# A change to a kernel

A Trainium2 kernel in raw Bass. Each change is traced through the code before it is run; then its result is given, and at the end why.

## The inputs

From the reference program:

~~~python
kernel_name = 'mk_perceiver_d2_seqx_r2_3db88a'
~~~

The reference program's inputs, by name, type and shape:

~~~text
x: float32 [4, 128, 512]
ctx_1024: float32 [4, 2048, 512]
mask_BxSxS2_bk1: bool [4, 128, 2048]
L0_xattn_Wq: float32 [512, 512]
L0_xattn_bq: float32 [512]
L0_xattn_Wk: float32 [512, 512]
L0_xattn_bk: float32 [512]
L0_xattn_Wv: float32 [512, 512]
L0_xattn_bv: float32 [512]
L0_xattn_scale: float32 [1, 1, 512]
L0_attn_Wq: float32 [512, 128]
L0_attn_bq: float32 [128]
L0_attn_Wk: float32 [512, 128]
L0_attn_bk: float32 [128]
L0_attn_Wv: float32 [512, 128]
L0_attn_bv: float32 [128]
L0_attn_Wg: float32 [512, 128]
L0_attn_bg: float32 [128]
L0_attn_Wo: float32 [128, 512]
L0_attn_bo: float32 [512]
L0_ffn_w1: float32 [512, 2048]
L0_ffn_b1: float32 [2048]
L0_ffn_w2: float32 [2048, 512]
L0_ffn_b2: float32 [512]
L1_xattn_Wq: float32 [512, 512]
L1_xattn_Wk: float32 [512, 512]
L1_xattn_Wv: float32 [512, 512]
L1_xattn_Wo: float32 [512, 512]
L1_attn_wq: float32 [1024, 512]
L1_attn_wk: float32 [1024, 512]
L1_attn_wv: float32 [1024, 512]
L1_attn_wo: float32 [512, 1024]
L1_ffn_gate_w: float32 [8, 512]
L1_ffn_w1: float32 [8, 512, 1408]
L1_ffn_w2: float32 [8, 1408, 512]
L1_ffn_w3: float32 [8, 512, 1408]
~~~

## The kernel

This version passes the check below. Parts that the changes do not touch are left out, as marked.

~~~python
from contextlib import ExitStack
import numpy as np
import concourse.bass as bass
from concourse import mybir
ALU = mybir.AluOpType
ACT = mybir.ActivationFunctionType
AX = mybir.AxisListType
F32 = mybir.dt.float32
F32R = mybir.dt.float32r
I32 = mybir.dt.int32
BF16 = mybir.dt.bfloat16
U8 = mybir.dt.uint8
NB = 4
MASKED = -float(2.0 ** 100)
NEG = -3.0e38
class Plan:
    def __init__(self, nc, ctx):
# ... lines 18 to 21 left out
        self.count = {}
        self.seen = {}
    def sem(self, name):
        if name not in self.sems:
            self.sems[name] = self.ctx.enter_context(self.nc.semaphore("s_" + name))
            self.count[name] = 0
    def tick(self, name, ins, by=1):
        self.sem(name)
        ins.then_inc(self.sems[name], by)
        self.count[name] += by
        return (name, self.count[name])
    def need(self, eng, *toks):
        for t in toks:
            if t is None:
                continue
            if isinstance(t, list):
                self.need(eng, *t)
                continue
            if self.seen.get((eng, t[0]), 0) < t[1]:
                self.eng[eng].wait_ge(self.sems[t[0]], t[1])
                self.seen[(eng, t[0])] = t[1]
    def dma(self, eng, name, dst, src):
        return self.tick(name, self.eng[eng].dma_start(dst, src), 16)
def build(nc, I, out, D, stop=99):
    ctx = ExitStack()
    with ctx:
        ctx.enter_context(nc.allow_low_precision(reason="f32r halves of a float32 split"))
        P = Plan(nc, ctx)
        need, tick, dma = P.need, P.tick, P.dma
        pe, act, dve, pool = nc.tensor, nc.scalar, nc.vector, nc.gpsimd
        base = (nc.sbuf_base + 127) // 128 * 128
        low = [base]
        def keep(name, shape, dt=F32):
            n = int(np.prod(shape[1:])) * (2 if dt == BF16 else 4)
            t = nc.alloc_sbuf_tensor_at(name, shape, dt, offset=low[0])
            low[0] += (n + 63) // 64 * 64
            return t
        class Region:
            def __init__(self, at):
                self.at = at
            def __call__(self, name, shape, dt=F32):
                n = int(np.prod(shape[1:])) * (2 if dt == BF16 else 4)
                t = nc.alloc_sbuf_tensor_at(name, shape, dt, offset=self.at)
                self.at += (n + 63) // 64 * 64
                assert self.at <= nc.sbuf_usable_end, (name, self.at)
                return t
        bank = [ctx.enter_context(nc.psum_tensor(f"bank{i}", [128, 512], F32)) for i in range(8)]
        free = [None] * 8
        def f(ap):
            return ap.bitcast(F32)
        def mm3(o, a, b, start, stop, skip=False):
            (ah, al), (bh, bl) = a, b
            pe.matmul(o, ah, bh, start=start, stop=False, skip_group_check=skip)
            pe.matmul(o, ah, bl, start=False, stop=False, skip_group_check=skip)
            return pe.matmul(o, al, bh, start=False, stop=stop, skip_group_check=skip)
        X = keep("X", [128, 4, 512])
        yt_at = low[0]
        YT = keep("YT", [128, 4, 512])
# ... lines 80 to 85 stand in the diff
        BNS = keep("BNS", [128, 4, 6])
        MV = keep("MV", [128, 4, 2])
        yn_at = low[0]
        YN = keep("YN", [128, 2, 512])
        fixed = low[0]
        x_tok = [None] * 4
        yt_readers = []
        st = {"yn": [None, None]}
        def norm_rate(b):
# ... lines 95 to 99 left out
            t = tick("dve", dve.tensor_scalar(SM[:, b:b + 1], MV[:, b, 1:2], 1e-5, None, ALU.add))
            need("act", t)
            return tick("act", act.activation(SM[:, 4 + b:5 + b], SM[:, b:b + 1], ACT.Sqrt))
        def norm_rows(b, t):
            need("dve", t)
            t = tick("dve", dve.reciprocal(SM[:, 8 + b:9 + b], SM[:, 4 + b:5 + b]))
            need("dve", t, st["yn"][b % 2])
            return tick("dve", dve.tensor_scalar(YN[:, b % 2, :], X[:, b, :], MV[:, b, 0:1], SM[:, 8 + b:9 + b],
                                                 ALU.subtract, ALU.mult))
        def norm_turn(b, t, bk, high=None):
            need("pe", t, t_c, free[bk])
            for c in range(4):
                m = pe.transpose(bank[bk][:, 128 * c:128 * c + 128], YN[:, b % 2, 128 * c:128 * c + 128], IDN[:])
            t = tick("pe", m)
            st["yn"][b % 2] = t
            need("act", t, *yt_readers)
            cs, o = slice(128 * b, 128 * b + 128), bank[bk][:].rearrange("p (c t) -> p c t", c=4)
            t = tick("act", act.copy((YT if high is None else high)[:, :, cs], o))
            if high is not None:
                need("dve", t, *yt_readers)
                t = tick("dve", dve.tensor_tensor(YTL[:, :, cs], o, f(high[:, :, cs]), ALU.subtract))
            free[bk] = t
            return t
        def layernorm(b, bk=None):
            return norm_turn(b, norm_rows(b, norm_rate(b)), b % 2 if bk is None else bk)
        def layernorm_all(bg, high=None):
# ... lines 126 to 129 left out
            for b in range(4):
                t_y.append(norm_turn(b, t_n[b], b % 2, high))
# ... lines 132 to 135 left out
        R = Region(fixed)
# ... lines 137 to 156 left out
        FA = R("FA", [128, NF + 1, 512])
        FB = R("FB", [128, NF + 1, 512])
        FH = R("FH", [128, NF, 512], F32R)
        FL = R("FL", [128, NF, 512], F32R)
# ... lines 161 to 168 left out
        RR = R("RR", [128, 72])
        QK = R("QK", [128, 3, 16])
        G = Region(nc.sbuf_usable_end // 64 * 64 - 29568)
# ... lines 172 to 193 left out
        sel2f = YN[:, 0, 0:128]
        t_sel = dma("sp", "ldsel", sel2f, I["sel2"])
        dma("sp", "ldx", IDN[:], I["idn"])
# ... lines 197 to 203 left out
        dma("sp", "ldw2", ONES[:], I["ones"])
# ... lines 205 to 207 left out
        for dst, k in ((GWT, "gw"), (GWO, "gwo"), (GBO, "gbo"), (GBV, "gbv"), (GB, "gb"), (GMI, "gm")):
            t_gw = dma("sp", "ldgw", dst[:], I[k])
        def bias_rows(dst, src, tmph, add):
            if add:
                t = tick("dve", dve.tensor_scalar(src, src, add, None, ALU.add))
# ... lines 213 to 217 left out
            t = tick("dve", dve.tensor_scalar(src, src, R01[:, 1:2], None, ALU.mult))
            need("dve", t)
            t = tick("dve", dve.scalar_tensor_tensor(out=dst, in0=f(tmph), scalar=R01[:, 0:1], in1=src,
                                                     op0=ALU.mult, op1=ALU.add))
# ... lines 222 to 224 left out
        t = tick("dve", dve.tensor_scalar(FB[:, 0], INV[:], -1.0, None, ALU.mult))
# ... lines 226 to 232 left out
        t = tick("dve", dve.tensor_scalar(FB[:, 0], FB[:, 1], 1.0, None, ALU.add))
# ... lines 234 to 239 left out
        st["yn"][0] = t_sel2
        need("dve", t_ln)
        t = tick("dve", dve.tensor_scalar(FB[:, 0], FB[:, 0], -1.0, None, ALU.add))
        need("dve", t)
        t = tick("dve", dve.scalar_tensor_tensor(out=KS, in0=FB[:, 0], scalar=0.0, in1=KS,
                                                 op0=ALU.is_equal, op1=ALU.add))
        need("dve", t)
        t = tick("dve", dve.scalar_tensor_tensor(out=FB[:, 0], in0=FB[:, 0], scalar=0.0, in1=FB[:, 0],
                                                 op0=ALU.is_equal, op1=ALU.add))
# ... lines 249 to 257 left out
        t = tick("dve", dve.tensor_tensor(FB[:, 0], FB[:, 0], FB[:, 1], ALU.mult))
        need("dve", t)
        t = tick("dve", dve.tensor_tensor(FB[:, 0], FB[:, 0], KS, ALU.mult))
        need("dve", t)
        t = tick("dve", dve.scalar_tensor_tensor(out=INV[:], in0=INV[:], scalar=0.0, in1=FB[:, 0],
                                                 op0=ALU.max, op1=ALU.add))
# ... lines 264 to 270 left out
        class Feature:
            def __init__(self, i, bk, t_mm):
# ... lines 273 to 275 left out
                t = tick("dve", dve.scalar_tensor_tensor(out=FA[:, s], in0=bank[bk][:], scalar=1e-6, in1=INV[:],
                                                         op0=ALU.max, op1=ALU.mult))
# ... lines 278 to 280 left out
            def cube(self):
                i, s = self.i, self.s
                need("dve", self.t_f2)
                t_f3 = tick("dve", dve.tensor_tensor(FA[:, s], FA[:, s], FB[:, s], ALU.mult))
# ... lines 285 to 287 left out
            def ratio(self):
# ... lines 289 to 292 left out
                t = tick("dve", dve.tensor_tensor(S2[:, i:i + 1], S2[:, i:i + 1], S1[:, i:i + 1], ALU.mult))
# ... lines 294 to 296 left out
        def q_side(b):
            t = norm_rows(b, norm_rate(b))
            yield
            t_yt = norm_turn(b, t, 2)
            yield
# ... lines 302 to 358 left out
        def scale_tile(F):
            i, s = F.i, F.i % NF
            need("act", F.t_r, *fh_free[s])
            t_hi = tick("act", act.activation(FH[:, s], FA[:, s], ACT.Copy, scale=RR[:, i:i + 1]))
            need("dve", t_hi, *fh_free[s])
            t_lo = tick("dve", dve.scalar_tensor_tensor(out=FL[:, s], in0=FA[:, s], scalar=RR[:, i:i + 1],
# ... lines 365 to 392 left out
        def finish_l0(b, t_kv):
# ... lines 394 to 419 left out
            t_o = tick("pe", m)
# ... lines 421 to 434 left out
            h16 = lambda ap: ap.rearrange("p (h d) -> p h d", h=16)
# ... lines 436 to 482 left out
        KDH, KDL, VD = D["kh"], D["kl"], D["v"]
# ... lines 484 to 503 left out
        def kv_batch(b):
            for g in range(8 * b, 8 * b + 8):
# ... lines 506 to 510 left out
                for c in range(2):
# ... lines 512 to 514 left out
                    for half in range(2):
                        cs = slice(256 * c + 128 * half, 256 * c + 128 * half + 128)
# ... lines 517 to 528 left out
                    rows, cols = slice(256 * c, 256 * c + 256), slice(256 * (g % 8), 256 * (g % 8) + 256)
# ... lines 530 to 534 left out
                for r in range(2):
# ... lines 536 to 538 left out
                    for k in range(4):
                        cs = slice(128 * r, 128 * r + 128)
# ... lines 541 to 561 left out
                    yield
            kv_done[b] = [bgs["kw"][0], bgs["kw"][1], bgs["vw"]]
        bgen = [None]
        def bg(n=1):
            for _ in range(n):
                if bgen[0] is not None and next(bgen[0], "end") == "end":
                    bgen[0] = None
        def bg_rest():
            while bgen[0] is not None:
# ... lines 571 to 573 left out
        for i in range(64 + 3):
            if i < 16 and i % 4 == 0:
                side.append(q_side(i // 4))
# ... lines 577 to 588 left out
            if 0 <= i - 3 < 64:
                t_kv = kvtile(F[i - 3])
                if (i - 3) % 16 == 15:
                    side.append(finish_l0((i - 3) // 16, t_kv))
# ... lines 593 to 601 left out
            if i == 64 and stop > 1:
# ... lines 603 to 605 left out
                bgen[0] = kv_batch(0)
# ... lines 607 to 617 left out
        bgs["wv"] = split_weights(WVT, WVS[:], [t_v1, x_tok[3], ("pe", P.count["pe"])])
# ... lines 619 to 628 left out
        for j, bk in enumerate((0, 1, 4)):
            need("pe", free[bk])
            for k in range(4):
                m = pe.matmul(bank[bk][:], GWT[:, j, k, :], YT[:, k, :], start=(k == 0), stop=(k == 3))
            t_p.append(tick("pe", m))
        need("pe", free[5])
        for b in range(4):
            for k in range(4):
                m = pe.matmul(bank[5][:, 128 * b:128 * b + 128], YT[:, k, 128 * b:128 * b + 128], GWT[:, 3, k, :],
# ... lines 638 to 642 left out
        free[1] = t_k
        need("act", t_p[2])
        t_g = tick("act", act.activation(GT0[:], bank[4][:], ACT.Sigmoid, bias=GB[:, 2:3]))
        free[4] = t_g
        need("dve", t_p[0])
        t_qq = tick("dve", dve.tensor_scalar(GQ[:], bank[0][:], GB[:, 0:1], None, ALU.add))
        free[0] = t_qq
# ... lines 650 to 652 left out
        t_v = tick("dve", dve.tensor_tensor(GV[:], b4(bank[5][:]), GBV[:].unsqueeze(1).broadcast_to([128, 4, 128]),
                                            ALU.add))
        free[5] = t_v
        need("dve", t_g, t_qq)
        t_qa = tick("dve", dve.tensor_tensor(GQA[:], GQ[:], GT0[:], ALU.mult))
# ... lines 658 to 660 left out
        for lev in range(-1, 7):
# ... lines 662 to 664 left out
            for b in range(4):
                bs = slice(128 * b, 128 * b + 128)
# ... lines 667 to 669 left out
            t_pt = tick("dve", dve.copy_predicated(b4(GP[:]), GM[:, lev + 1, :].unsqueeze(1).broadcast_to([128, 4, 128]),
                                                   b4(bank[bk][:])))
            free[bk] = t_pt
            if 0 <= lev < 6:
                sz = 1 << lev
                n = 512 // sz // 2
                src, dst = tt[lev % 2], tt[(lev + 1) % 2]
                tv = src[:, 0:2 * n].rearrange("p (n two) -> p n two", two=2)
                qv = GQA[:].rearrange("p (n two s) -> p n two s", two=2, s=sz)
                kv = GK[:].rearrange("p (n two s) -> p n two s", two=2, s=sz)
                need("dve", t_tt, t_qa, t_kb)
                t_qa = tick("dve", dve.tensor_tensor(qv[:, :, 1, :], qv[:, :, 1, :],
                                                     tv[:, :, 0].unsqueeze(2).broadcast_to([128, n, sz]), ALU.mult))
                t_kb = tick("dve", dve.tensor_tensor(kv[:, :, 0, :], kv[:, :, 0, :],
                                                     tv[:, :, 1].unsqueeze(2).broadcast_to([128, n, sz]), ALU.mult))
                t_tt = tick("dve", dve.tensor_tensor(dst[:, 0:n], tv[:, :, 0], tv[:, :, 1], ALU.mult))
            bg(2)
        need("pe", t_pt, t_v, free[0])
        for b in range(4):
            bs = slice(128 * b, 128 * b + 128)
# ... lines 690 to 693 left out
        free[0] = t
        bg(2)
        need("pe", t)
        for b in range(4):
# ... lines 698 to 700 left out
            t = tick("dve", dve.tensor_tensor(X[:, b, :], X[:, b, :], bank[4 + b][:], ALU.add))
            free[4 + b] = t
            need("dve", t)
            x_tok[b] = tick("dve", dve.tensor_tensor(X[:, b, :], X[:, b, :], GBO[:], ALU.add))
        WT = Region(g_at)
# ... lines 706 to 710 left out
        def finish_at(n):
# ... lines 712 to 717 left out
            need("sp", t, *so_far(), *[(k, v) for k, v in P.count.items() if k.startswith(("kw", "vw", "qd"))])
# ... lines 719 to 721 left out
        YTH = Region(wq_at)("YTH", [128, 4, 512], F32R)
        HTL = Region(wq_at + 8192)("HTL", [128, 2, 512], F32R)
# ... lines 724 to 743 left out
        for j in range(17):
# ... lines 745 to 762 left out
            if j >= 1:
# ... lines 764 to 766 left out
                for b in range(4):
                    bs = slice(128 * b, 128 * b + 128)
# ... lines 769 to 771 left out
        for b in range(4):
            need("dve", t_y, x_tok[b])
            t = tick("dve", dve.tensor_tensor(X[:, b, :], X[:, b, :], bank[4 + b][:], ALU.add))
            free[4 + b] = t
            need("dve", t)
            x_tok[b] = tick("dve", dve.tensor_tensor(X[:, b, :], X[:, b, :], B2R[:], ALU.add))
        if finish_at(3):
# ... lines 779 to 786 stand in the diff
        al = Region(at_t)
        QH = al("QH", [128, 4, 512], F32R)
        QL = al("QL", [128, 4, 512], F32R)
        NP = 4
        PTH = A("PTH", [128, NP, 512], F32R)
        PTL = A("PTL", [128, NP, 512], F32R)
        assert A.at <= g_at
        A = Region(wq_at)
        MASK = A("MASK", [128, 2, 2048], BF16)
# ... lines 796 to 805 stand in the diff
            need(e, *fg)
        t_yt = layernorm_all(bg)
        bg(2)
        need("pe", t_wa, t_wq, *t_yt)
        for c in range(4):
            bk = c % 2
            need("pe", free[bk])
            for k in range(4):
                m = pe.matmul(bank[bk][:], WQ1[:, k, 128 * c:128 * c + 128], YT[:, k, :],
                              start=(k == 0), stop=(k == 3))
            t = tick("pe", m)
            need("act", t)
            t1 = tick("act", act.copy(QH[:, c], bank[bk][:]))
            need("dve", t1)
            t2 = free[bk] = tick("dve", dve.tensor_tensor(QL[:, c], bank[bk][:], f(QH[:, c]), ALU.subtract))
            bg(1)
# ... lines 822 to 835 stand in the diff
        tt_free = [[t_qd] * 4 for _ in range(4)]
        pt_free = [None] * 4
        sb_n = 0
        tb_n = 0
        mask_free = [None, None]
        mu_free = None
        t_mk = {}
        t_qs = {}
        def load_qs(b, half):
            hs = slice(8 * half, 8 * half + 8)
            need("sp", t_qd, qs_free[half])
            dma("sp", f"ldqs{half}", f(QS[0:32, hs]), q_dram("qh", b)[:, hs])
            dma("sp", f"ldqs{half}", f(QS[32:64, hs]), q_dram("qh", b)[:, hs])
            t_qs[(b, half)] = dma("sp", f"ldqs{half}", f(QS[64:96, hs]), q_dram("ql", b)[:, hs])
        def load_vg(g):
            if g < 32:
                b, h = g // 8, 2 * (g % 8)
                while kv_done[b] is None:
# ... lines 854 to 857 left out
        def load_head(n):
            if n >= 64:
                return
            b, h = n // 16, n % 16
            if h == 0:
                while kv_done[b] is None:
                    bg()
                need("sp", *kv_done[b])
# ... lines 866 to 879 stand in the diff
            nonlocal sb_n
            n, kc = g // 4, g % 4
# ... lines 882 to 894 stand in the diff
                1.0, NEG, ALU.add, ALU.max, MX[:, n % 4, kc:kc + 1]))
# ... lines 896 to 902 stand in the diff
                    load_qs(b + 1, h // 8)
            if h == 15:
                mask_free[b % 2] = t2
                if b < 2:
                    load_mask(b + 2)
            need("dve", t2)
            t = tick("dve", dve.tensor_reduce(MX[:, n % 4, 4:5], MX[:, n % 4, 0:4], AX.X, ALU.max))
            need("dve", t)
            t = tick("dve", dve.tensor_scalar(MX[:, n % 4, 5:6], MX[:, n % 4, 4:5], -SC1, None, ALU.mult))
            t_m[n] = t
        def exp_chunk(g):
            n, kc = g // 4, g % 4
            if n >= 64:
                return
            b, h, sl, cs = n // 16, n % 16, n % 4, slice(512 * kc, 512 * kc + 512)
            need("act", t_m[n])
            t_e[(n, kc)] = tick("act", act.activation(TT[:, sl, cs], TT[:, sl, cs], ACT.Exp, bias=MX[:, n % 4, 5:6],
                                                      scale=SC1, accum_out=SUM[:, b % 2, h, kc:kc + 1]))
        t_ots = [None]
        ots_free = [None]
        t_ev = {}
        def turn_piece(g):
            nonlocal tb_n
            p, pc = g // 8, g % 8
            bk, q = 5 + tb_n % 2, g % NP
            tb_n += 1
            need("pe", t_e[(2 * p, pc // 2)], t_e[(2 * p + 1, pc // 2)], t_c, free[bk])
            for j in range(4):
                kt, n = 2 * pc + j // 2, 2 * p + j % 2
                m = pe.transpose(bank[bk][:, 128 * j:128 * j + 128], TT[:, n % 4, 128 * kt:128 * kt + 128], IDN[:])
# ... lines 933 to 940 left out
        def value_piece(g):
            p, pc, q = g // 8, g % 8, g % NP
            hp = p % 8
            if pc == 0:
                vbank[0] = 7 if bgen[0] is not None or p % 2 else 3
            vb = vbank[0]
            need("pe", t_ev[g], free[vb], t_vl[p])
            for j in range(2):
                kt = 2 * pc + j
                v = VG[:, p % 2, kt, :]
                js = slice(256 * j, 256 * j + 256)
# ... lines 952 to 958 left out
            need("act", t, ots_free[0])
            need("dve", t, ots_free[0])
            t1 = tick("act", act.copy(OTS[0:64, hp, :], bank[vb][0:64, 0:128]))
            t2 = tick("dve", dve.tensor_copy(OTS[64:128, hp, :], bank[vb][64:128, 128:256]))
            free[vb] = t_ots[0] = [t1, t2]
            if hp == 7:
                closing.append(close_batch(p // 8))
        closing = []
        vbank = [7]
        def close_batch(b):
            nonlocal tb_n
            yield
            need("dve", t_e[(16 * b + 15, 3)])
            t_rs = tick("dve", dve.tensor_reduce(RS[:], SUM[:, b % 2], AX.X, ALU.add))
# ... lines 973 to 1007 stand in the diff
        R = Region(fixed)
        WA = R("WA", [128, 3, 4, 1024])
        WO2 = R("WO2", [128, 8, 512])
        RC = R("RC", [128, 2, 64])
        CM = R("CM", [128, 128])
        assert R.at <= B1.at
        next_loads = [(WA[:, w, k], I["wqkv"][:, w, k]) for w in range(3) for k in range(4)]
        next_loads += [(WO2[:, 2 * j:2 * j + 2], I["wo2"][:, 2 * j:2 * j + 2]) for j in range(4)]
        next_loads += [(RC[:], I["rope"]), (CM[:], I["causal"])]
        pt_free = [None] * NP
# ... lines 1018 to 1025 stand in the diff
        bg(6)
        for g in range(12):
            score_chunk(g)
            if g >= 4:
                exp_chunk(g - 4)
            if g in (4, 8):
                load_vg(g // 4 - 1)
            bg(1)
        for g in range(256 + 2):
            if g < 256:
                turn_piece(g)
                score_chunk(g + 12)
                exp_chunk(g + 8)
            if g >= 2:
                if closing and next(closing[0], "end") == "end":
                    closing.pop()
                if g % 8 == 2:
                    bg(1)
# ... lines 1044 to 1050 stand in the diff
                t_wb = dma("sp", "ldb", *next_loads.pop(0))
        for _ in closing.pop():
            pass
        assert not next_loads
        yt_readers[:] = [ots_free[0], t_mk[3]]
        if finish_at(4):
            return
        RT = R("RT", [128, 2, 2, 512])
        QR = R("QR", [128, 2, 1024])
        KR = R("KR", [128, 2, 1024])
        VV = R("VV", [128, 2, 1024])
        QT2 = R("QT2", [128, 8, 128])
        KT2 = R("KT2", [128, 8, 128])
        T2 = R("T2", [128, 16, 128])
# ... lines 1065 to 1067 left out
        M2 = R("M2", [128, 4, 16])
# ... lines 1069 to 1071 left out
        TP = Region(io_at)
        IO = TP("IO", [128, 128])
        SLOT = TP("SLOT", [128, 4])
        TRI = TP("TRI", [128, 128])
        GAT = TP("GAT", [128, 4, 8])
        TIE = TP("TIE", [128, 8, 8])
        SCO = TP("SCO", [128, 4, 8])
# ... lines 1079 to 1085 left out
        over = Region(fixed)
        EW += [over(f"EW{j}", [128, 2048]) for j in range(2, 10)]
        NE = len(EW)
        GTILES = [4] * 8 + [3]
        GWIDTH = [512] * 4 + [384] * 2 + [512] * 3
        GAT0 = [sum(t * w for t, w in zip(GTILES[:g], GWIDTH)) for g in range(9)]
        t_ew = {}
        def load_group(q, *toks):
            if q < 72:
                e, g = divmod(q, 9)
# ... lines 1096 to 1102 stand in the diff
        t_yt = [None] * 4
        need("pe", t_wb)
        need("dve", t_wb)
        pr_n = 0
        rt_free = [None, None]
        qr_free = [None, None]
        kr_free = [None, None]
        vv_free = [None, None]
        t_qr, t_kr, t_vv = {}, {}, {}
        def project(b, w):
# ... lines 1113 to 1115 left out
            for n in range(2):
# ... lines 1117 to 1119 left out
                for k in range(4):
                    m = pe.matmul(bank[bk][:], YT[:, k, 128 * b:128 * b + 128], WA[:, w, k, 512 * n:512 * n + 512],
                                  start=(k == 0), stop=(k == 3))
                t = tick("pe", m)
                if w == 2:
# ... lines 1125 to 1127 left out
                    yield
# ... lines 1129 to 1133 left out
                tick("dve", dve.tensor_tensor(ta, ps, RC[:, 0].unsqueeze(1).broadcast_to([128, 8, 64]), ALU.mult))
                tick("dve", dve.tensor_tensor(tb[:, :, 0:32], ps[:, :, 32:64],
                                              RC[:, 1, 0:32].unsqueeze(1).broadcast_to([128, 8, 32]), ALU.mult))
                t = free[bk] = tick("dve", dve.tensor_tensor(tb[:, :, 32:64], ps[:, :, 0:32],
                                                             RC[:, 1, 32:64].unsqueeze(1).broadcast_to([128, 8, 32]),
                                                             ALU.mult))
                dst, fr, tk = ((QR, qr_free, t_qr), (KR, kr_free, t_kr))[w]
                need("pool", t, fr[s])
                t = tick("pool", pool.tensor_tensor(dst[:, s, 512 * n:512 * n + 512], RT[:, pr_n % 2, 0],
                                                    RT[:, pr_n % 2, 1], ALU.add))
                rt_free[pr_n % 2] = tk[b] = t
                yt_readers[:] = [("pe", P.count["pe"])]
                yield
        tr_n = 0
        def turn(dst, src, blocks, t_src, t_dst_free, engs):
# ... lines 1149 to 1151 left out
            for j0 in range(0, blocks, 4):
# ... lines 1153 to 1155 left out
                for j in range(4):
                    m = pe.transpose(bank[bk][:, 128 * j:128 * j + 128], src(j0 + j), IDN[:])
# ... lines 1158 to 1160 left out
                t = free[bk] = tick(e, (dve.tensor_copy if e == "dve" else act.copy)(dst(j0), bank[bk][:].rearrange("p (a b) -> p a b", a=4)))
                t_last.append(t)
            return t_last, t_pe
        t_sc, t_avb, t_wo = None, None, None
        def route(b):
            t_y = layernorm(b)
            need("act", ("dve", P.count["dve"]))
            t = tick("act", act.copy(XLH[:, b], YN[:, b % 2]))
            need("dve", t)
            t = tick("dve", dve.tensor_tensor(XLL[:, b], YN[:, b % 2], f(XLH[:, b]), ALU.subtract))
            st["yn"][b % 2] = [st["yn"][b % 2], t]
            yield
            need("pe", t_ec, t_y, free[7])
            need("dve", t_ec)
            for k in range(4):
                m = pe.matmul(bank[7][:, 0:8], YT[:, k, 128 * b:128 * b + 128], GAT[:, k, :],
# ... lines 1177 to 1182 left out
            yield
# ... lines 1184 to 1186 left out
            t = tick("dve", dve.tensor_reduce(SM2[:, 4 + b:5 + b], SCO[:, b], AX.X, ALU.add))
# ... lines 1188 to 1190 left out
            t = tick("dve", dve.tensor_scalar(SCO[:, b], SCO[:, b], SM2[:, 4 + b:5 + b], None, ALU.mult))
# ... lines 1192 to 1196 left out
            own = SCO[:, b, :].unsqueeze(2).broadcast_to([128, 8, 8])
            oth = SCO[:, b, :].unsqueeze(1).broadcast_to([128, 8, 8])
            tick("dve", dve.tensor_tensor(cmp[0], oth, own, ALU.is_gt))
            t = tick("dve", dve.tensor_tensor(cmp[1], oth, own, ALU.is_equal))
            need("dve", t)
            t = tick("dve", dve.tensor_tensor(cmp[1], cmp[1], TIE[:], ALU.mult))
            need("dve", t)
            t = tick("dve", dve.tensor_tensor(cmp[0], cmp[0], cmp[1], ALU.add))
            need("dve", t)
            t = tick("dve", dve.tensor_reduce(IND[:, b, :], cmp[0], AX.X, ALU.add))
            need("dve", t)
            t_ind[b] = tick("dve", dve.tensor_scalar(IND[:, b, :], IND[:, b, :], 1.5, None, ALU.is_lt))
        t_ind = [None] * 4
        def attend(b, fill):
            nonlocal t_sc, t_avb, t_wo
            s = b % 2
            tq, qr_free[s] = turn(lambda j: QT2[:, j:j + 4, :], lambda j: QR[:, s, 128 * j:128 * j + 128], 8,
                                  t_qr[b], t_sc, ["act"])
            tk, kr_free[s] = turn(lambda j: KT2[:, j:j + 4, :], lambda j: KR[:, s, 128 * j:128 * j + 128], 8,
# ... lines 1216 to 1239 stand in the diff
            need("act", t)
            for h in range(16):
                t = tick("act", act.activation(T2[:, h, :], T2[:, h, :], ACT.Exp, bias=M2[:, 1, h:h + 1], scale=0.125,
                                               accum_out=M2[:, 2, h:h + 1]))
            fill("x", 2)
            tp, t_avb = turn(lambda j: P2[:, j:j + 4, :], lambda j: T2[:, j, :], 16, t, None, ["act", "dve"])
            need("dve", t)
            t_rs = tick("dve", dve.reciprocal(M2[:, 3, :], M2[:, 2, :]))
# ... lines 1248 to 1256 left out
            need("dve", t, t_rs)
            for n in range(2):
                t = free[4 + n] = tick("dve", dve.tensor_tensor(
                    O2[:, 512 * n:512 * n + 512].rearrange("p (h d) -> p h d", h=8),
                    bank[4 + n][:].rearrange("p (h d) -> p h d", h=8),
                    M2[:, 3, 8 * n:8 * n + 8].unsqueeze(2).broadcast_to([128, 8, 64]), ALU.mult))
# ... lines 1263 to 1270 left out
            x_tok[b] = free[6] = tick("dve", dve.tensor_tensor(X[:, b, :], X[:, b, :], bank[6][:], ALU.add))
# ... lines 1272 to 1275 left out
        def attend_all(b):
            values = project(b, 2)
            others = (y for w in range(2) for y in project(b + 1, w)) if b < 3 else iter(())
            def fill(kind, n=1):
# ... lines 1280 to 1285 left out
                if routing[0] is not None:
# ... lines 1287 to 1294 left out
            if routing[0] is not None:
# ... lines 1296 to 1308 left out
        R = Region(fixed + 8 * 8192)
        NR = 4
        WS = R("WS", [128, NR, 2, 1024], F32R)
        lo = Region(yt_at)
        HTH = [lo("HTH_0", [128, 11, 128], F32R), R("HTH_1", [128, 11, 128], F32R)]
        GS = [lo("GS0", [128, 4, 128], F32R), R("GS1", [128, 4, 128], F32R)]
        SELE = Region(yn_at)("SELE", [128, 8, 128], F32R)
# ... lines 1316 to 1333 left out
        t_z = tick("act", act.activation(POST[:], IO[:, 0:1].broadcast_to([128, 512]), ACT.Copy, scale=0.0))
        need("pe", *t_ind, free[3], free[1], t_c)
        for b in range(4):
            for i in range(b + 1):
                m = pe.matmul(bank[3][:, 8 * b:8 * b + 8], TRI[:] if i == b else ONES[:], IND[:, i, :],
                              start=(i == 0), stop=(i == b))
        t = tick("pe", m)
        for i in range(4):
            m = pe.matmul(bank[1][:, 0:8], ONES[:], IND[:, i, :], start=(i == 0), stop=(i == 3))
        t_n = tick("pe", m)
        need("dve", t)
        t = tick("dve", dve.scalar_tensor_tensor(out=POS[:], in0=bank[3][:, 0:32].rearrange("p (b e) -> p b e", b=4),
                                                 scalar=1.0, in1=IND[:], op0=ALU.add, op1=ALU.mult))
        free[3] = t
        need("dve", t)
        t = tick("dve", dve.tensor_scalar(POS[:], POS[:], -1.0, None, ALU.add))
        need("pe", t, free[2])
        for b in range(4):
            m = pe.transpose(bank[2][0:8, 128 * b:128 * b + 128], POS[:, b, :], IDN[:])
# ... lines 1353 to 1360 left out
        E = P.eng
        count = {eng: {} for eng in ("pe", "act", "dve", "sp")}
        def load_count(eng, e):
            need(eng, t_cnt)
            count[eng][e] = E[eng].value_load(CNT[0:1, e:e + 1], min_val=0, max_val=512)
        owed = {}
        def when(eng, e, body, settle=()):
            before, seen = dict(P.count), dict(P.seen)
            with E[eng].If(count[eng][e] > 128):
                body()
            P.seen = seen
            for n, v in P.count.items():
                if v > before.get(n, 0):
                    owed[n] = owed.get(n, 0) + v - before.get(n, 0)
            if settle:
                with E[eng].Else():
                    for n in settle:
                        E[eng].drain().then_inc(P.sems[n], owed.pop(n))
# ... lines 1379 to 1382 left out
        def half(i):
# ... lines 1384 to 1387 left out
        def split_half(i):
            if i >= 8 * 18:
                return
            q, w, at, n = half(i)
# ... lines 1392 to 1394 left out
            t_hi = tick("act", act.copy(WS[:, s, 0, 0:n * w], src))
            low = "pool" if i % 6 == 5 else "dve"
            need(low, t_hi)
            t_lo = tick(low, E[low].tensor_tensor(WS[:, s, 1, 0:n * w], src, f(WS[:, s, 0, 0:n * w]), ALU.subtract))
            part[i] = (t_hi, t_lo)
            ew_read.setdefault(q, []).append(t_lo)
            if i % 2:
                load_group(q + NE, *ew_read[q])
        def times_half(i, o, a, start, stop):
            q, w, at, n = half(i)
# ... lines 1405 to 1421 left out
        for v in range(2):
            T[v]["hh"] = [t_z, t_z]
            T[v]["h"] = [None] * 3
            T[v]["htt"] = [None] * 3
        def pick(e, v):
            need("dve", T[v]["gs"])
            for i in range(4):
                t = tick(SEM[v]["dve"], dve.tensor_scalar(GS[v][:, i, :], IO[:], 128.0 * v, POS[:, i, e:e + 1], ALU.add,
# ... lines 1430 to 1465 left out
        def hidden_pe(v, n, bk, sem):
# ... lines 1467 to 1469 left out
            T[v]["hh"][n % 2] = T[v]["ht_pe"] = tick(sem, m)
# ... lines 1471 to 1485 left out
        def gate(v, n, bk):
# ... lines 1487 to 1583 left out
        for e in range(8):
# ... lines 1585 to 1587 left out
            for g in range(6):
# ... lines 1589 to 1606 left out
                if wi:
                    gate(0, n, bk)
# ... lines 1609 to 1654 left out
        own = {"xsp0": "sp", "xsp1": "sp", "xpe": "pe", "xact": "act", "xdve": "dve"}
        todo = {}
        def put(eng, fn, *args, **kw):
            todo[eng].append([fn, args, kw, None])
        def mark(eng, by=1, name=None):
            name = name or "x" + eng
            P.sem(name)
            P.count[name] += by
            todo[eng][-1][3] = (P.sems[name], by)
            return (name, P.count[name])
        def wait(eng, *toks):
            for t in toks:
                if t is not None and P.seen.get((eng, t[0]), 0) < t[1]:
                    todo[eng].append([E[eng].wait_ge, (P.sems[t[0]], t[1]), {}, None])
                    P.seen[(eng, t[0])] = t[1]
        def far_block(e, kb):
            v = 0
            for i in range(4):
                put("dve", dve.tensor_scalar, GS[v][:, i, :], IO[:], 128.0 * kb, POS[:, i, e:e + 1], ALU.add, ALU.is_equal)
# ... lines 1674 to 1688 left out
            for c in range(4):
                put("pe", pe.transpose, bank[2][:, 128 * c:128 * c + 128], HS[v][:, 128 * c:128 * c + 128], IDN[:])
# ... lines 1691 to 1697 left out
            put("dve", dve.tensor_scalar, G1[v][:], bank[3][:], SLOT[:, kb:kb + 1], None, ALU.is_equal)
# ... lines 1699 to 1701 left out
            for g in range(9):
# ... lines 1703 to 1730 left out
                if g in (1, 3, 5):
# ... lines 1732 to 1734 left out
                    put("dve", dve.tensor_tensor, HH[v][:, 0, 0:w], HS[v][:, 0:w], o, ALU.mult)
                    t_h = mark("dve")
                    wait("pe", t_h)
                    for j in range(nj):
                        put("pe", pe.transpose, bank[2][:, 128 * j:128 * j + 128], HH[v][:, 0, 128 * j:128 * j + 128],
                            IDN[:])
# ... lines 1741 to 1758 left out
            for eng in engines:
                wait(eng, *[(o, P.count[o]) for o in own])
        fin = [(k, P.count[k]) for k in ("pe", "act", "dve", "pool", "pe1", "peg", "pes", "act1", "dve1")]
        blocks = {}
        for e in range(8):
            for kb in (2, 3):
                todo = {eng: [] for eng in engines}
                before, seen = {o: P.count.get(o, 0) for o in own}, dict(P.seen)
                far_block(e, kb)
                P.seen = seen
                blocks[e, kb] = todo, {o: P.count[o] - before[o] for o in own}
        for eng in engines:
            need(eng, *fin)
            load_count(eng, 8)
            with E[eng].If(count[eng][8] > 256):
                for e in range(8):
                    load_count(eng, e)
                    for kb in (2, 3):
                        todo, by = blocks[e, kb]
                        with E[eng].If(count[eng][e] > 128 * kb):
                            for fn, args, kw, inc in todo[eng]:
                                ins = fn(*args, **kw)
                                if inc is not None:
                                    ins.then_inc(*inc)
                        with E[eng].Else():
                            for o in own:
                                if own[o] == eng:
                                    E[eng].drain().then_inc(P.sems[o], by[o])
                        E[eng].end_ifs()
            E[eng].end_ifs()
        for i in range(4):
            x_tok[i] = tick("dve", dve.tensor_tensor(X[:, i, :], X[:, i, :], bank[4 + i][:], ALU.add))
        finish_at(stop)
def layouts(inputs):
    a = {k: np.asarray(v) for k, v in inputs.items()}
    kp = lambda w: np.ascontiguousarray(w.reshape(-1, 128, w.shape[-1]).transpose(1, 0, 2))
    rep = lambda v: np.ascontiguousarray(np.broadcast_to(v.reshape(1, -1), (128, v.size)))
    ar = {}
    ar["x"] = np.ascontiguousarray(a["x"].transpose(1, 0, 2))
    c = a["ctx_1024"].reshape(32, 2, 128, 4, 128)
    ar["ctxN"] = np.ascontiguousarray(c.reshape(32, 2, 128, 512).transpose(0, 2, 1, 3))
    ar["ctxT"] = np.ascontiguousarray(c.transpose(0, 4, 3, 1, 2).reshape(32, 128, 4, 256))
# ... lines 1801 to 1804 left out
    ar["idn"] = np.eye(128, dtype=np.float32)
    ar["ones"] = np.ones((128, 128), np.float32)
    r01 = np.zeros((128, 2), np.float32)
    r01[0, 0] = r01[1, 1] = 1
    ar["r01"] = r01
    sel2 = np.zeros((128, 128), np.float32)
    sel2[:2] = 1
    ar["sel2"] = sel2
    i = np.arange(128)
    ar["blk"] = (i[:, None] // 32 == i[None, :] // 32).astype(np.float32)
    ar["gw"] = np.ascontiguousarray(np.stack([kp(a["L0_attn_W" + n]) for n in "qkgv"], 1))
    ar["gwo"] = a["L0_attn_Wo"]
    ar["gbo"], ar["gbv"] = rep(a["L0_attn_bo"]), rep(a["L0_attn_bv"])
    ar["gb"] = np.ascontiguousarray(np.stack([a["L0_attn_b" + n] for n in "qkgv"], 1))
    gm = np.zeros((128, 8, 128), np.uint8)
    gm[:, 0] = np.eye(128)
    for lev in range(7):
        z = i >> lev
        gm[:, lev + 1] = (z[:, None] % 2 == 0) & (z[None, :] == z[:, None] + 1)
    ar["gm"] = gm.view(np.int32)
# ... lines 1825 to 1833 stand in the diff
    ar["mask"] = np.ascontiguousarray(a["mask_BxSxS2_bk1"]).view(np.int32)
    ar["wqkv"] = np.ascontiguousarray(np.stack([kp(a["L1_attn_w" + n].T) for n in "qkv"], 1))
    ar["wo2"] = kp(a["L1_attn_wo"].T)
    freqs = np.outer(np.arange(128, dtype=np.float32),
                     np.float32(1.0) / np.float32(10000.0) ** (np.arange(0, 64, 2, dtype=np.float32) / np.float32(64)))
    co, si = np.cos(freqs).astype(np.float32), np.sin(freqs).astype(np.float32)
    ar["rope"] = np.ascontiguousarray(np.stack([np.concatenate([co, co], 1), np.concatenate([-si, si], 1)], 1))
    ar["causal"] = np.where(i[:, None] >= i[None, :], 0.0, MASKED).astype(np.float32)
    ar["iota"] = np.ascontiguousarray(np.broadcast_to(np.arange(128, dtype=np.float32), (128, 128)))
    ar["slot"] = (i[:, None] + 128 * np.arange(4)[None, :]).astype(np.float32)
    ar["tri"] = (i[:, None] < i[None, :]).astype(np.float32)
    ar["gate"] = kp(a["L1_ffn_gate_w"].T)
    j = np.arange(8)
    ar["tie"] = np.ascontiguousarray(np.broadcast_to((j[None, :] < j[:, None]).astype(np.float32), (128, 8, 8)))
    sele = np.zeros((128, 8, 128), np.float32)
# ... lines 1849 to 1854 left out
    ar["ewg"] = np.ascontiguousarray(np.concatenate([g.reshape(8, 128, -1) for g in groups], 2))
    return ar
def program(nc, ar, stop=99):
    I = {k: nc.dram_tensor("in_" + k, v.shape, mybir.dt.from_np(v.dtype), kind="ExternalInput").ap()
         for k, v in ar.items()}
    out = nc.dram_tensor("out", [128, 4, 512], F32, kind="ExternalOutput").ap()
    D = {k: nc.dram_tensor("tmp_" + k, s, F32, kind="Internal").ap()
# ... lines 1862 to 1867 left out
    ar = layouts(inputs)
# ... lines 1869 to 1872 left out
~~~

## The check

Each version is built for the chip and then run in the instruction-level simulator with its race detector on. The run must end, and the outputs must be finite and agree with the reference within bounds. A version can fail by a data race, a semaphore race, a deadlock, NaN or inf, wrong values, a read of memory that it has not written, or a refusal by the build. The simulator fills memory that was never written with NaN and refuses most reads of bytes that still belong to an earlier tile.

## Change 1, to the kernel above

~~~diff
--- before.py
+++ after.py
@@ -80,6 +80,7 @@
         YTL = nc.alloc_sbuf_tensor_at("YTL", [128, 4, 512], F32R, offset=yt_at)
         IDN = keep("IDN", [128, 128])
         ONES = keep("ONES", [128, 128])
+        sel2_at = low[0]
         SEL2 = keep("SEL2", [128, 128], F32R)
         R01 = keep("R01", [128, 2])
         SM = keep("SM", [128, 64])
@@ -779,8 +780,8 @@
             return
         A = Region(B1.at)
         QS = A("QS", [128, 16, 128], F32R)
-        NK = 2
-        KST = A("KST", [128, NK, 2048], F32R)
+        NK = 3
+        KST = A("KST", [128, 2, 2048], F32R)
         VG = A("VG", [128, 2, 16, 128], F32R)
         at_t = A.at
         TT = A("TT", [128, 4, 2048])
@@ -796,10 +797,15 @@
         MUI = YT[:, 3, :].bitcast(I32)
         MU = YT[:, 3, :].bitcast(U8)
         OTS = YT[:, 0:2, :].rearrange("p a (c q) -> p (a c) q", c=4)
-        LR = YT[:, 2, 0:256].rearrange("p (a q) -> p a q", a=2)
+        R2 = YT[0:16, 2, :].rearrange("p (a q) -> p a q", a=4)
+        PAR = nc.alloc_sbuf_tensor_at("PAR", [128, 128], F32, offset=sel2_at)
+        OWN = SM[0:16, 16:24]
         MX = A("MX", [128, 4, 8])
         SUM = A("SUM", [128, 2, 16, 4])
         RS = A("RS", [128, 16])
+        KSA = Region(yn_at)("KSA", [128, 1024], F32R)
+        KSB = A("KSB", [128, 1024], F32R)
+        KEYS = [[KST[:, j, 0:1024], KST[:, j, 1024:2048]] for j in range(2)] + [[KSA[:], KSB[:]]]
         SC1 = float(np.float32(1.0) / np.sqrt(np.float32(32.0)))
         fg = so_far()
         for e in ("sp", "act", "dve"):
@@ -822,14 +828,15 @@
         yt_readers[:] = [t]
         t_wq1 = t
         need("sp", t2, t_wq1)
-        t_lr = dma("sp", "ldlr", LR, I["lr"])
+        dma("sp", "ldlr", PAR[:], I["par"])
+        t_lr = dma("sp", "ldlr", OWN, I["own"])
         for src, dst in ((QH, D["qh"]), (QL, D["ql"])):
             t_qd = dma("sp", "qd", dst.rearrange("(c p) t -> p c t", p=128), f(src[:]))
         bg_rest()
         def q_dram(k, b):
             return D[k].rearrange("(h r) t -> r h t", r=32)[:, :, 128 * b:128 * b + 128]
         qs_free = [None, None]
-        k_free = [None] * NK
+        k_free = [None, None, st["yn"]]
         t_kl = {}
         vg_free = [None, None]
         t_vl = {}
@@ -866,14 +873,20 @@
             sl = n % NK
             need("sp", k_free[sl])
             rows = slice(32 * h, 32 * h + 32)
-            dma("sp", f"ldk{sl}", f(KST[0:32, sl]), KDH[b, rows, :])
-            dma("sp", f"ldk{sl}", f(KST[32:64, sl]), KDL[b, rows, :])
-            t_kl[n] = dma("sp", f"ldk{sl}", f(KST[64:96, sl]), KDH[b, rows, :])
+            halves = [(KEYS[sl][j], slice(1024 * j, 1024 * j + 1024)) for j in range(2)]
+            if sl < 2:
+                halves = [(KST[:, sl], slice(0, 2048))]
+            for dst, cs in halves:
+                t_hi = dma("sp", f"ldkh{sl}", f(dst[0:32]), KDH[b, rows, cs])
+            for dst, cs in halves:
+                t_lo = dma("sp", f"ldkl{sl}", f(dst[32:64]), KDL[b, rows, cs])
+            need("pool", t_hi, k_free[sl], ("pool", P.count["pool"]))
+            t_kl[n] = [[tick("pool", pool.tensor_copy(dst[64:96], f(dst[0:32]))), t_lo] for dst in KEYS[sl]]
         def load_mask(b):
             nonlocal mu_free
             need("sp", mu_free)
             t = dma("sp", "ldm", MUI, I["mask"][b])
-            need("pool", t, mask_free[b % 2])
+            need("pool", t, mask_free[b % 2], ("pool", P.count["pool"]))
             mu_free = t_mk[b] = tick("pool", pool.tensor_scalar(MASK[:, b % 2], MU, MASKED, None, ALU.mult))
         t_e, t_m = {}, {}
         def score_chunk(g):
@@ -882,13 +895,13 @@
             if n >= 64:
                 return
             b, h, sl, ks = n // 16, n % 16, n % 4, n % NK
-            need("pe", t_kl[n], t_qs[(b, h // 8)])
+            need("pe", t_kl[n][kc // 2], t_qs[(b, h // 8)])
             need("dve", t_mk[b], tt_free[sl][kc])
             bk = (0, 1, 4)[sb_n % 3]
             sb_n += 1
             need("pe", free[bk])
-            t = tick("pe", pe.matmul(bank[bk][:], QS[0:96, h, :], KST[0:96, ks, 512 * kc:512 * kc + 512],
-                                     start=True, stop=True))
+            keys = KEYS[ks][kc // 2][0:96, 512 * (kc % 2):512 * (kc % 2) + 512]
+            t = tick("pe", pe.matmul(bank[bk][:], QS[0:96, h, :], keys, start=True, stop=True))
             need("dve", t)
             t2 = free[bk] = tick("dve", dve.tensor_tensor_reduce(
                 TT[:, sl, 512 * kc:512 * kc + 512], bank[bk][:], MASK[:, b % 2, 512 * kc:512 * kc + 512],
@@ -896,7 +909,7 @@
             if kc < 3:
                 return
             k_free[ks] = t
-            load_head(n + 2)
+            load_head(n + NK)
             if h % 8 == 7:
                 qs_free[h // 8] = t
                 if b < 3:
@@ -973,35 +986,46 @@
             need("dve", t_rs)
             t_rs = tick("dve", dve.reciprocal(RS[:], RS[:]))
             need("dve", t_rs)
+            bk = 5 + tb_n % 2
+            tb_n += 1
+            need("pe", t_rs, free[bk])
+            t = tick("pe", pe.transpose(bank[bk][0:16, 0:128], RS[:], IDN[:]))
+            yield
+            need("dve", t, ots_free[0])
+            t_rst = free[bk] = tick("dve", dve.tensor_copy(ONES[0:16, :], bank[bk][0:16, 0:128]))
             t_o = []
-            yield
-            for g in range(4):
-                dg = YN[:, g % 2].rearrange("p (h q) -> p h q", h=4)
-                need("dve", st["yn"][g % 2])
-                t = tick("dve", dve.tensor_tensor(dg, IDN[:].unsqueeze(1).broadcast_to([128, 4, 128]),
-                                                  RS[:, 4 * g:4 * g + 4].unsqueeze(2).broadcast_to([128, 4, 128]),
+            t = None
+            for half in range(2):
+                need("dve", t_rst, t, t_lr)
+                t = tick("dve", dve.tensor_tensor(R2, ONES[0:16, :].unsqueeze(1).broadcast_to([16, 4, 128]),
+                                                  OWN[:, 4 * half:4 * half + 4].unsqueeze(2).broadcast_to([16, 4, 128]),
                                                   ALU.mult))
-                if g % 2 == 0:
+                if bgen[0] is None:
+                    bk = 2
+                else:
                     bk = 5 + tb_n % 2
                     tb_n += 1
-                need("pe", t, free[bk])
-                dv = YN[:, g % 2].rearrange("p (a two q) -> p a two q", a=2, two=2)
-                o = bank[bk][:, 256 * (g % 2):256 * (g % 2) + 256].rearrange("p (a q) -> p a q", a=2)
-                need("pe", t_lr)
-                pe.matmul(o, LR[:, 0, :], dv[:, :, 0, :], start=True, stop=False)
-                t = st["yn"][g % 2] = tick("pe", pe.matmul(o, LR[:, 1, :], dv[:, :, 1, :], start=False, stop=True))
-                if g % 2:
-                    need("dve", t, t_ots[0])
-                    og = OTS[:, 2 * g - 2:2 * g + 2, :]
-                    t = free[bk] = tick("dve", dve.tensor_tensor(og, og, bank[bk][:].rearrange("p (a q) -> p a q", a=4),
-                                                                 ALU.mult))
-                    t_o.append(t)
-                    yield
-            bk = 5 + tb_n % 2
-            tb_n += 1
+                need("pe", t, t_lr, free[bk])
+                t = tick("pe", pe.matmul(bank[bk][:].rearrange("p (a q) -> p a q", a=4), PAR[0:16, :], R2,
+                                         start=True, stop=True))
+                yield
+                need("dve", t, t_ots[0])
+                og = OTS[:, 4 * half:4 * half + 4, :]
+                free[bk] = tick("dve", dve.tensor_tensor(og, og, bank[bk][:].rearrange("p (a q) -> p a q", a=4),
+                                                         ALU.mult))
+                t_o.append(free[bk])
+            yield
+            spread = bgen[0] is None
+            if spread:
+                bk = 2
+            else:
+                bk = 5 + tb_n % 2
+                tb_n += 1
             need("pe", *t_o, free[bk])
             for c in range(8):
                 m = pe.matmul(bank[bk][:], OTS[:, c, :], WO1[:, c, :], start=(c == 0), stop=(c == 7))
+                if spread and c % 3 == 2:
+                    yield
             t = ots_free[0] = tick("pe", m)
             need("dve", t)
             x_tok[b] = free[bk] = tick("dve", dve.tensor_tensor(X[:, b, :], X[:, b, :], bank[bk][:], ALU.add))
@@ -1018,8 +1042,8 @@
         load_qs(0, 0)
         need("pool", t_wq1)
         load_mask(0)
-        load_head(0)
-        load_head(1)
+        for n in range(NK):
+            load_head(n)
         load_qs(0, 1)
         load_mask(1)
         bgen[0] = (x for b in range(1, 4) for x in kv_batch(b))
@@ -1044,7 +1068,7 @@
                 value_piece(g - 2)
             if g % 8 != 2:
                 bg(1)
-            if g < 56 and g % 3 == 0:
+            if g < 42 and g % 3 == 0:
                 bg(1)
             if bgen[0] is None and g % 4 == 0 and next_loads:
                 need("sp", *bgs["free"], *kv_done[3])
@@ -1096,7 +1120,7 @@
                 n = GTILES[g] * GWIDTH[g]
                 need("sp", *toks)
                 t_ew[q] = dma("sp", f"ldew{q % NE}", EW[q % NE][:, 0:n], I["ewg"][e][:, GAT0[g]:GAT0[g] + n])
-        for dst, k in ((IO, "iota"), (SLOT, "slot"), (TRI, "tri"), (GAT, "gate"), (TIE, "tie")):
+        for dst, k in ((IO, "iota"), (SLOT, "slot"), (TRI, "tri"), (GAT, "gate"), (TIE, "tie"), (ONES, "ones")):
             t_ec = dma("sp", "ldec", dst[:], I[k])
         for q in range(2):
             load_group(q)
@@ -1216,24 +1240,25 @@
                                   t_kr[b], t_sc, ["act", "dve"])
             fill("r")
             need("pe", *tq, *tk)
-            for half in range(2):
-                for hh in range(8):
-                    bk = 4 + 2 * half + hh // 4
-                    h = 2 * hh + half
-                    if hh % 4 == 0:
-                        need("pe", free[bk])
-                    r = slice(64 * half, 64 * half + 64)
-                    m = pe.matmul(bank[bk][:, 128 * (hh % 4):128 * (hh % 4) + 128], QT2[r, hh, :], KT2[r, hh, :],
-                                  start=True, stop=True)
-                    if hh % 4 == 3:
-                        t_sc = tick("pe", m)
-                        need("dve", t_sc, t_avb)
-                        for q in range(hh - 3, hh + 1):
-                            h = 2 * q + half
-                            t = tick("dve", dve.tensor_tensor_reduce(
-                                T2[:, h, :], bank[bk][:, 128 * (q % 4):128 * (q % 4) + 128], CM[:], 1.0, NEG,
-                                ALU.add, ALU.max, M2[:, 0, h:h + 1]))
-                        free[bk] = t
+            for quad in range(2):
+                need("pe", free[4 + quad], free[6 + quad])
+                t_half = [None, None]
+                for hh in range(4 * quad, 4 * quad + 4):
+                    for half in range(2):
+                        r = slice(64 * half, 64 * half + 64)
+                        m = pe.matmul(bank[4 + 2 * half + quad][:, 128 * (hh % 4):128 * (hh % 4) + 128],
+                                      QT2[r, hh, :], KT2[r, hh, :], start=True, stop=True)
+                        if hh % 4 == 3:
+                            t_half[half] = t_sc = tick("pe", m)
+                for half in range(2):
+                    bk = 4 + 2 * half + quad
+                    need("dve", t_half[half], t_avb)
+                    for q in range(4):
+                        h = 2 * (4 * quad + q) + half
+                        t = tick("dve", dve.tensor_tensor_reduce(
+                            T2[:, h, :], bank[bk][:, 128 * q:128 * q + 128], CM[:], 1.0, NEG,
+                            ALU.add, ALU.max, M2[:, 0, h:h + 1]))
+                    free[bk] = t
             need("dve", t)
             t = tick("dve", dve.tensor_scalar(M2[:, 1, :], M2[:, 0, :], -0.125, None, ALU.mult))
             fill("v")
@@ -1825,9 +1850,11 @@
     ar["L1k"], ar["L1v"], ar["L1q"] = (kp(a["L1_xattn_W" + n].T) for n in "kvq")
     wo = a["L1_xattn_Wo"].T.reshape(8, 2, 1, 32, 512)
     ar["L1o"] = kp(np.broadcast_to(wo, (8, 2, 2, 32, 512)).reshape(1024, 512))
-    lr = np.zeros((128, 2, 128), np.float32)
-    lr[:, 0, :64] = lr[:, 1, 64:] = 1
-    ar["lr"] = lr
+    h16 = np.arange(16)
+    par = np.zeros((128, 128), np.float32)
+    par[:16] = h16[:, None] % 2 == i[None, :] // 64
+    ar["par"] = par
+    ar["own"] = (h16[:, None] // 2 == np.arange(8)[None, :]).astype(np.float32)
     ar["w1"], ar["w2"] = kp(a["L0_ffn_w1"]), kp(a["L0_ffn_w2"])
     ar["b1"] = np.ascontiguousarray(a["L0_ffn_b1"].reshape(16, 128).T)
     ar["b2"] = rep(a["L0_ffn_b2"])
~~~

### Trace

1. Hunks in order.
- `sel2_at` records the address of `SEL2`.
- `NK = 3`; `KST` stays at two slots.
- `LR` goes. New: `R2` on `YT[0:16, 2, :]`, `PAR` at `sel2_at`, `OWN` in `SM[0:16, 16:24]`, `KSA` at `yn_at` (over `YN`), `KSB` in region `A` at `wq_at`, `KEYS`.
- `ldlr` now loads `PAR` and `OWN`.
- `k_free` gains `st["yn"]`.
- `load_head`: semaphores `ldkh{sl}`, `ldkl{sl}`; the third DMA becomes a GpSimd copy of partitions 0:32 to 64:96.
- `load_mask` waits on the pool count.
- `score_chunk` reads `KEYS[ks][kc // 2]`; prefetch `n + NK`.
- `close_batch`: transpose of `RS`, copy into `ONES[0:16]`, `R2`, matmul with `PAR`, bank 2 once `bgen[0] is None`, new yields.
- Three heads preloaded; extra `bg` up to `g < 42`.
- `ONES` reloaded on `ldec`.
- `attend`: score matmuls interleave halves, banks 4 to 7.
- Layouts `par`, `own`.

2. Key loads. Head 0, slot 0: one DMA on `ldkh0` (16), one on `ldkl0` (16); two pool copies, one per 1024 columns. Head 2, slot 2: two DMAs per semaphore, `t_hi = ("ldkh2", 32)`, `t_lo = ("ldkl2", 32)`, both full counts. Can a later head's DMA fill an earlier wait? Head 5 is issued after `need("sp", k_free[2])`, the `kc == 3` matmul of head 2; PE waited `ldkl2 >= 32` and the pool tick, and pool waited `ldkh2 >= 32`. No overlap on a semaphore. Head 63 uses slot 0, loaded from `n = 60`; `n >= 64` returns. PE reads rows 0:32 covered through pool's `t_hi` wait, rows 32:64 through `t_lo`, rows 64:96 through the copy tick. Chunks 0,1 take half 0, columns 0 and 512; chunks 2,3 half 1. Rows hold hi, lo, hi against `QS` qh, qh, ql, as before.

3. Pool neighbours. Each copy pair and each mask op is preceded by `need("pool", ..., ("pool", P.count["pool"]))`; the two copies of a pair touch disjoint columns. Overwriting rows 64:96 waits on `k_free[sl]`. Operands are SBUF only, 32 partitions starting at 0 and 64. The source is float32, the destination float32r; a value already rounded as a hi half stays the same. Whether the builder accepts the partition shift and this dtype on GpSimd, the Trainium skill does not say.

4. `KSA` over `YN`: 1024 × 4 = 4096 bytes = `YN` [2, 512] × 4. `k_free[2] = st["yn"]` is the list that `norm_turn` updates in place; at `load_head(2)` it holds the last transposes of `layernorm_all`, and SP and pool both wait on it. The old `YN` use in `close_batch` is removed. The next `YN` writer is `norm_rows` on DVE, waiting `st["yn"]`, which no longer covers the score matmuls on `KSA`. Does that race? The last reader is head 62; DVE ran `need("dve", t)` on each of its matmuls inside `score_chunk`, which closes it.

5. `KSB` over `wq_at`. `MASK` 8192 + `MX` 128 + `SUM` 512 + `RS` 64 + `KSB` 4096 = 12992 bytes. `WQ1` read as `[128, 4, 512]` float32 is 8192 bytes, `HTL` ends at 8192 + 4096 = 12288. `KSB` spans 8896 to 12992, so 704 bytes pass the end of `HTL`. What lies there is declared in lines left out. SP waited on `fg` and `t_wq1` before the first load, pool on `t_wq1`. The printed lines show no live tensor there.

6. `PAR` and `OWN`. `PAR` overwrites `SEL2` after `need("sp", *fg)`; its readers are left out. The two DMAs share `ldlr`, and both consumers wait for 32, the full count: `need("dve", t_rst, t, t_lr)` and `need("pe", t, t_lr, free[bk])`. Printed uses of `SM` cover columns 0:12, so 16:24 is clear of them.

7. `close_batch`, first part. After the reciprocal, PE waits `t_rs` and `free[bk]`, transposes `RS` [128,16] to `bank[bk][0:16, 0:128]`, then yields with `free[bk]` stale. Can `turn_piece` take that bank before the copy? With `tb_n = 70`, the transpose takes bank 5, `tb_n = 71`; the next `turn_piece` takes bank 6; then `next(closing[0])` sets `free[5] = t_rst`; the following piece on bank 5 waits on it. One piece per step, so the bank is safe. The next batch's write of `RS` follows DVE's wait on this transpose.

8. `ONES[0:16]` overwritten. Rewrite for batch b+1 waits `ots_free[0]`, the Wo matmul of batch b, which PE issued after `t_o`, later on DVE than the `R2` products. The reload on `ldec` restores ones; PE waits `t_ec`, the full count, in `route` before the `ONES` matmuls. SP's wait before that reload is left out; the five sibling loads sit at the same point, and its order against batch 3's `ONES` reads cannot be traced. Any use of `ONES` by `kv_batch` is also left out.

9. Values. `ONES[h, q] = RS[q, h]`; `R2[h, a, q] = RS[q, h]·[h//2 == 4·half + a]`; `PAR[h, p] = [h%2 == p//64]`. The product is `RS[q, 2(4·half + a) + p//64]`, matching `OTS[p, hp]`. Half 1 rewrites `R2` after waiting `t`, the half 0 matmul; across batches `ots_free[0]` covers it. Output 512 float32, one bank.

10. Yields against `OTS`. Batch 0: `value_piece(63)` at g = 65 appends; steps run at 66 (first yield), 67 (transpose), 68 (half 0 matmul), 69, 70 (last scale), 71 Wo. Spread: yields after c = 2, 5, so 71, 72, 73, with `ots_free[0]` set at 73. The next `OTS` write is `value_piece(71)` at g = 73, which comes after the closing step in that trip and waits the new `ots_free[0]`. `t_ots[0]` is unchanged until then. It fits with no spare step. Unspread, banks alternate as in step 7 and Wo has no yield.

11. Bank 2. Used only when `bgen[0] is None`, with `free[2]`; the banks of `kv_batch` are left out. Within bank 2, half 1 waits `free[2]` from half 0's scale, Wo waits half 1's; no other matmul starts a group there during the spread accumulation, since turns use 5/6, scores 0/1/4, values 7/3.

12. `attend`. Quad 0 uses banks 4 and 6, quad 1 banks 5 and 7, each waited by `free`. The Trainium skill, "PSUM — Partial Sum Buffer", forbids different row tiles in one bank at once; here rows 0:64 and 64:128 write different banks. DVE reads bank 4 after `t_half[0]` while PE finishes bank 6. Head index `2(4·quad + q) + half` equals `2·hh + half`. `t_sc` ends as the last matmul. The `M2[:, 1]` op waits the last DVE tick.

13. Weighing. No printed line shows a certain fault. Open risks: builder acceptance of the GpSimd copy, the 704 bytes past `HTL`, the `ONES` reload order. The riskiest traced access is the new `OTS` write at g = 73, closed by `need("act", t, ots_free[0])` after the Wo tick. A pass is forecast.

Verdict before the run: it passes the check (chance of passing: 62 in 100).

### Result

The version passed the check. It also gave the right result on a Trainium2 chip.

## Why change 1 passed

A near version failed with a data race:

~~~text
RaceCondition: Serialization hazard (Pool instruction with Q7 core 4 writing SBUF partitions 64-79 then Pool instruction with Q7 core 0 writing SBUF partitions 64-79): the earlier instruction is Pool instruction #130 and engine Pool is only synchronized with Pool instructions through #129 when the current instruction issues; two Q7 cores both reading, or both writing, the same 16 SBUF partitions at the same time can corrupt data and hang the Pool engine (seen on trn2 hardware). Make the Pool engine wait for the earlier instruction's completion before it issues the current one.
Earlier instruction:
[cut]
~~~

From that version to this one:

~~~diff
--- before.py
+++ after.py
@@ -881,5 +881,5 @@
             for dst, cs in halves:
                 t_lo = dma("sp", f"ldkl{sl}", f(dst[32:64]), KDL[b, rows, cs])
-            need("pool", t_hi, k_free[sl])
+            need("pool", t_hi, k_free[sl], ("pool", P.count["pool"]))
             t_kl[n] = [[tick("pool", pool.tensor_copy(dst[64:96], f(dst[0:32]))), t_lo] for dst in KEYS[sl]]
         def load_mask(b):
@@ -887,5 +887,5 @@
             need("sp", mu_free)
             t = dma("sp", "ldm", MUI, I["mask"][b])
-            need("pool", t, mask_free[b % 2])
+            need("pool", t, mask_free[b % 2], ("pool", P.count["pool"]))
             mu_free = t_mk[b] = tick("pool", pool.tensor_scalar(MASK[:, b % 2], MU, MASKED, None, ALU.mult))
         t_e, t_m = {}, {}
~~~

The new GpSimd copy `pool.tensor_copy(dst[64:96], f(dst[0:32]))` is the weak place. The message states the rule: two Q7 cores must not both read, or both write, the same 16 partitions at once, so Pool must wait for the earlier instruction to complete. Columns play no part in it.

Cores are counted from the operand's start partition. The mask op writes `MASK[:, b % 2]` from partition 0, so core 4 writes 64-79. The copy's output starts at 64, so core 0 writes 64-79. The near version's message names core 4 first and core 0 second, likely a mask op followed by a key copy, the order of `load_mask(0)` and `load_head(0)`. The tiles differ, so neither `t_hi` nor `k_free[sl]` orders the pair. The Trainium skill, "GPSIMD Engine Reference", states that a core begins the next Pool instruction while other cores still work on the previous one.

The term `("pool", P.count["pool"])` in `load_head` closes that order. The same term in `load_mask` closes the reverse, copy then mask, which the run did not report. The two copies of a pair need no wait between them because both put the same core on the same partitions and they write disjoint columns. Before the change no printed Pool instruction started its output at partition 64.

The trace in hindsight. The forecast was right, but the deciding wait was seen without its cause. Step 3 quotes `("pool", P.count["pool"])` before each copy pair and mask op, yet names no hazard that it closes, and clears the pair by "disjoint columns", which the message's rule ignores; against that rule equal start partitions protect the pair. Step 13 ranks the `OTS` write riskiest instead. 

Steps 5, 6, 8 and 11 rested on left-out lines, and bank 5 in step 7 was an assumed example. The result settles the builder's acceptance of the shifted GpSimd copy, the 704 bytes past `HTL`, and the order of the `ONES` reload as far as the race detector checks it.

To carry over. When a change adds a GpSimd instruction whose output starts at another partition than its Pool neighbours, count the Q7 cores from each operand's start partition.
